# A change to a kernel

A Trainium2 kernel in raw Bass. Each change is traced through the code before it is run; then its result is given, and at the end why.

## The inputs

From the reference program:

~~~python
kernel_name = 'mk_audio_tower_d4_tok_audfeat512_r4_869778'
~~~

The reference program's inputs, by name, type and shape:

~~~text
x: float32 [4, 750, 128]
L0_tok_W: float32 [128, 640]
L0_tok_b: float32 [128]
L0_tok_gamma: float32 [128]
L0_tok_beta: float32 [128]
L0_attn_W_qkv: float32 [128, 256]
L0_attn_gn_qkv_scale: float32 [256]
L0_attn_gn_qkv_bias: float32 [256]
L0_attn_rel_emb: float32 [32, 511]
L0_attn_gn_out_scale: float32 [128]
L0_attn_gn_out_bias: float32 [128]
L0_ffn_rc_w1: float32 [128, 128, 3]
L0_ffn_rc_b1: float32 [128]
L0_ffn_rc_w2: float32 [10, 128, 3]
L0_ffn_rc_b2: float32 [10]
L0_ffn_sh_w1: float32 [512, 128, 9]
L0_ffn_sh_b1: float32 [512]
L0_ffn_sh_w2: float32 [128, 512, 1]
L0_ffn_sh_b2: float32 [128]
L0_ffn_e_w1: float32 [10, 128, 512]
L0_ffn_e_b1: float32 [10, 512]
L0_ffn_e_w2: float32 [10, 512, 128]
L0_ffn_e_b2: float32 [10, 128]
L0_ffn_ln_g: float32 [128]
L0_ffn_ln_b: float32 [128]
L1_attn_Wq: float32 [128, 128]
L1_attn_bq: float32 [128]
L1_attn_Wk: float32 [128, 128]
L1_attn_bk: float32 [128]
L1_ffn_attn_w: float32 [128, 1]
L1_ffn_attn_b: float32 [1]
L1_ffn_gate_w: float32 [128, 8]
L1_ffn_gate_b: float32 [8]
L1_ffn_w1: float32 [8, 128, 512]
L1_ffn_b1: float32 [8, 512]
L1_ffn_w2: float32 [8, 512, 128]
L1_ffn_b2: float32 [8, 128]
L2_attn_W1: float32 [128, 10]
L2_attn_W2: float32 [10, 128]
L2_ffn_router_w: float32 [128, 8]
L2_ffn_router_b: float32 [8]
L2_ffn_Wi: float32 [8, 128, 512]
L2_ffn_Wh: float32 [8, 128, 512]
L2_ffn_b: float32 [8, 512]
L2_ffn_Wo: float32 [8, 128, 128]
L2_ffn_bo: float32 [8, 128]
L3_attn_Wl: float32 [16, 128, 128]
L3_attn_bl: float32 [16, 128]
L3_attn_Wq: float32 [16, 128, 32]
L3_attn_Wk: float32 [16, 128, 32]
L3_attn_Wv: float32 [16, 128, 32]
L3_attn_Wo: float32 [128, 512]
L3_attn_bo: float32 [128]
L3_ffn_Wg: float32 [128, 8]
L3_ffn_W1: float32 [8, 128, 512]
L3_ffn_b1: float32 [8, 512]
L3_ffn_W2: float32 [8, 512, 128]
L3_ffn_b2: float32 [8, 128]
L3_ffn_ln_g: float32 [128]
L3_ffn_ln_b: float32 [128]
L3_ffn_out_g: float32 [128]
L3_ffn_out_b: float32 [128]
~~~

## The kernel

This version passes the check below. Parts that the changes do not touch are left out, as marked.

~~~python
from contextlib import ExitStack
import numpy as np
import concourse.bass as bass
from concourse import mybir
ALU = mybir.AluOpType
ACT = mybir.ActivationFunctionType
AX = mybir.AxisListType
F32 = mybir.dt.float32
BF16 = mybir.dt.bfloat16
U32 = mybir.dt.uint32
F32R = mybir.dt.float32r
P = 128
B = 4
S_IN = 750
CONTEXT = 5
# ... lines 16 to 22 stand in the diff
LEAD = 8
ZW = LEAD + B * LP
BANK = 512
class Chain:
    def __init__(self, eng, sem, turn=0, per_turn=0):
        self.eng, self.sem, self.base, self.per_turn, self.n = eng, sem, turn * per_turn, per_turn, 0
    def link(self, ins):
        self.n += 1
        ins.then_inc(self.sem, 1)
        self.eng.wait_ge(self.sem, self.base + self.n)
    def end(self):
        assert self.n == self.per_turn, (self.n, self.per_turn)
def apart(eng, passed):
    eng.sem_inc(passed, 1)
class Alloc:
# ... lines 38 to 41 left out
    def clear(self):
        if self.used:
            numbers = sorted(s.num for s in self.used)
            first = numbers[0]
            for n, after in zip(numbers, numbers[1:] + [None]):
                if after != n + 1:
                    self.nc.gpsimd.sem_clear(range(first, n + 1))
                    first = after
            self.nc.all_engine_barrier()
    def sb(self, name, shape, dt=F32):
        return self.ctx.enter_context(self.nc.sbuf_tensor(f"{self.stage}_{name}", shape, dt))
    def ps(self, name, shape, dt=F32):
        return self.ctx.enter_context(self.nc.psum_tensor(f"{self.stage}_{name}", shape, dt))
    def sem(self, name):
        self.used.append(self.ctx.enter_context(self.nc.semaphore(f"{self.stage}_{name}")))
        return self.used[-1]
    def sems(self, name, n):
        return [self.sem(f"{name}{i}") for i in range(n)]
def h_chunk(hT, b, half):
    return hT[:, bass.ds(b * L + half * HALF, HALF)]
def z_chunk(zT, b, half, shift=0):
    return zT[:, bass.ds(b * LP + (half * HALF + LEAD + shift), HALF)]
def load_constants(nc, io, K):
# ... lines 65 to 81 stand in the diff
            dve.wait_ge(filled, 3)
def token_conv(nc, io, K):
    hT = K["hT"]
    with ExitStack() as ctx:
        a = Alloc(nc, ctx, "tok")
        x = a.sb("x", [P, B * S_IN])
        w = a.sb("w", [P, CONTEXT, P])
        cols = a.sb("cols", [P, 3])
        stats = a.sb("stats", [P, 2 * B * 6])
# ... lines 91 to 93 left out
        x_in, w_in = a.sem("x_in"), a.sem("w_in")
        conv_done, acc_used, y_done, var_done, sd_done, chain = (a.sem(n) for n in (
            "conv_done", "acc_used", "y_done", "var_done", "sd_done", "chain"))
        block = ctx.enter_context(nc.Block())
        @block.sync
        def _(sp):
            sp.dma_start(w[:], io["tok_w"]).then_inc(w_in, 16)
            sp.dma_start(cols[:], io["tok_cols"]).then_inc(w_in, 16)
# ... lines 102 to 115 left out
        def _(act):
            act.sem_inc(acc_used, 2)
            act.wait_ge(w_in, 32)
            with act.Fori(0, B) as b:
                for half in range(2):
                    act.wait_ge(conv_done, b * 2 + half + 1)
                    nc.scalar.activation(h_chunk(hT, b, half), acc[half][:, 0:HALF], ACT.Relu,
                                         bias=cols[:, 0:1]).then_inc(acc_used, 1)
            act.wait_ge(var_done, 1)
            nc.scalar.activation(s[:, 0:1], mv[:, 1:2], ACT.Sqrt, bias=K["eps5"][:, 0:1]).then_inc(sd_done, 1)
        @block.vector
        def _(dve):
            with dve.Fori(0, B) as b:
                for half in range(2):
                    dve.wait_ge(acc_used, b * 2 + half + 3)
                    nc.vector.bn_stats(stats[:, bass.ds(b * 12 + half * 6, 6)],
                                       h_chunk(hT, b, half)).then_inc(y_done, 1)
            dve.wait_ge(y_done, 2 * B)
            nc.vector.bn_aggr(mv[:], stats[:]).then_inc(var_done, 1)
            dve.wait_ge(var_done, 1)
            dve.wait_ge(sd_done, 1)
            c = Chain(dve, chain)
            c.link(nc.vector.reciprocal(s[:, 1:2], s[:, 0:1]))
            c.link(nc.vector.tensor_tensor(s[:, 2:3], s[:, 1:2], cols[:, 1:2], ALU.mult))
# ... lines 140 to 250 stand in the diff
        a = Alloc(nc, ctx, "tower")
        K = {
# ... lines 253 to 260 stand in the diff
            "eps4": a.sb("eps4", [P, 1]),
        }
        K["iota_d"] = io["iota"]
        load_constants(nc, io, K)
        for n in range(len(STAGES)):
            if n > 0:
                layer_norm(nc, K, f"ln{n}")
            STAGES[n](nc, io, K, scratch)
        written = a.sem("written")
        block = ctx.enter_context(nc.Block())
        @block.sync
        def _(sp):
            sp.dma_start(out, K["hT"][:]).then_inc(written, 16)
# ... lines 274 to 280 left out
REL = 2 * REL_L - 2
FAR = L - 1 - REL
SKEW_TILES = REL // P + 1
SKEW_W = [REL - P * t for t in range(SKEW_TILES)]
SKEW_PAD = [-(-w // P) * P for w in SKEW_W]
SKEW_ROW = BANK + P
# ... lines 287 to 289 left out
def split3(nc, c, parts, src, rest, done):
    c.link(nc.vector.tensor_copy(parts[0], src))
    c.link(nc.vector.tensor_tensor(rest, src, parts[0], ALU.subtract))
# ... lines 293 to 296 left out
def split2(nc, dve, src, masked, hi, lo, high, n):
    nc.vector.tensor_scalar(masked.bitcast(U32), src.bitcast(U32), HIGH_BITS, None, ALU.bitwise_and).then_inc(high, 1)
    dve.wait_ge(high, n)
    nc.vector.tensor_copy(hi, masked)
    return nc.vector.tensor_tensor(lo, src, masked, ALU.subtract)
def three_passes(nc, out, w, x, start, stop):
    terms = ((0, 0), (0, 1), (1, 0))
    for n, (i, j) in enumerate(terms):
        mm = nc.tensor.matmul(out, w[i], x[j], start=(start and n == 0),
                              stop=(stop and n == len(terms) - 1))
    return mm
class GroupNorm:
    def __init__(self, a, name, avg, cols, g_ps, eps):
        self.avg, self.cols, self.g_ps, self.eps = avg, cols, g_ps, eps
        self.passed = a.sem(f"{name}_passed")
        self.stats = a.sb(f"{name}_stats", [P, 12])
        self.work = a.sb(f"{name}_work", [P, 8])
        self.mean_in, self.g_mean, self.spread_in, self.g_var, self.sd_done, self.affine_ready = (
            a.sem(f"{name}_{s}") for s in ("mean_in", "g_mean", "spread_in", "g_var", "sd_done", "affine_ready"))
    LINKS = 6
    def dve(self, nc, dve, c, x, n):
# ... lines 318 to 325 left out
        nc.vector.scalar_tensor_tensor(out=w[:, 3:4], in0=w[:, 2:3], scalar=w[:, 2:3], in1=w[:, 1:2],
                                       op0=ALU.mult, op1=ALU.add).then_inc(self.spread_in, 1)
        dve.wait_ge(self.sd_done, n + 1)
        c.link(nc.vector.reciprocal(w[:, 5:6], w[:, 4:5]))
        c.link(nc.vector.tensor_tensor(w[:, 6:7], w[:, 5:6], self.cols[:, 0:1], ALU.mult))
        c.link(nc.vector.tensor_tensor(w[:, 7:8], w[:, 6:7], g[:, 0:1], ALU.mult))
        nc.vector.tensor_tensor(w[:, 7:8], self.cols[:, 1:2], w[:, 7:8], ALU.subtract).then_inc(self.affine_ready, 1)
# ... lines 333 to 337 left out
    def act(self, nc, act, n):
        act.wait_ge(self.g_var, n + 1)
        nc.scalar.activation(self.work[:, 4:5], self.g_ps[:, 1:2], ACT.Sqrt, bias=self.eps).then_inc(self.sd_done, 1)
def rel_projection(nc, io, K, scratch, v_tok, rel96, relv):
    zT = K["zT"]
    lhs_d, rhs_d = scratch["rel_lhs"], scratch["rel_rhs"]
    with ExitStack() as ctx:
        a = Alloc(nc, ctx, "relproj")
        w = a.sb("w", [P, 2, P])
        cols = a.sb("cols", [P, 2, 2])
# ... lines 348 to 353 left out
        zeros = a.sb("zeros", [P, SKEW_ROW])
# ... lines 355 to 362 left out
        gn = [GroupNorm(a, ("qk", "v")[j], gavg[:], cols[:, j, :], g_ps[j], K["eps4"][:, 0:1]) for j in range(2)]
        x_ps = (qk_ps, v_ps)
        w_in, proj_done, norm_done, split_done, turned, turn_used, chain, filled, stacked, rel_in, rel_split, zeroed, rel_stacked, once = (
            a.sem(n) for n in ("w_in", "proj_done", "norm_done", "split_done", "turned", "turn_used", "chain",
# ... lines 367 to 369 left out
        def _(sp):
            sp.dma_start(w[:], io["rel_w"]).then_inc(w_in, 16)
            sp.dma_start(cols[:], io["rel_gn"]).then_inc(w_in, 16)
# ... lines 373 to 378 left out
            for name in ("rel_bias", "rel_probs"):
                for slot in range(2):
                    for t in range(SKEW_TILES):
                        sp.dma_start(scratch[name][slot, t], zeros[:]).then_inc(zeroed, 16)
# ... lines 383 to 388 left out
            with sp.Fori(0, B) as b:
                sp.wait_ge(split_done, b + 2)
                for s in range(NPART):
                    for row, src in ((s, 0), (s + NPART, 1)):
                        sp.dma_start(lhs_d[bass.ds(b * HEADS0, HEADS0), row * QD:row * QD + QD, :],
                                     parts[src * 64:src * 64 + 64, LEFT_PART[s], :]).then_inc(stacked, 16)
# ... lines 395 to 398 left out
        def _(pe):
            pe.wait_ge(w_in, 64)
            with pe.Fori(0, B) as b:
                pe.wait_ge(norm_done, b * 2 + 2)
                for j in range(2):
                    nc.tensor.matmul(x_ps[j][:, 0:BANK], w[:, j, :], zT[:, bass.ds(b * LP + LEAD, BANK)],
                                     start=True, stop=True)
                    nc.tensor.matmul(x_ps[j][:, BANK:L], w[:, j, :], zT[:, bass.ds(b * LP + (LEAD + BANK), L - BANK)],
# ... lines 407 to 415 left out
        def _(act):
            act.sem_inc(norm_done, 2)
            act.wait_ge(filled, 3)
            with act.Fori(0, B) as b:
# ... lines 420 to 423 left out
                nc.scalar.activation(qk[:, 0:L], qk_ps[:, 0:L], ACT.Identity, bias=gn[0].work[:, 7:8],
# ... lines 425 to 464 left out
        self.first = isinstance(m, int) and self.n == 0
        self.early = isinstance(m, int) and self.n < 2
def rel_attention(nc, io, K, scratch, v_tok, rel96, relv):
    with ExitStack() as ctx:
# ... lines 469 to 472 left out
        bias = [[a.sb(f"bias{i}_{t}", [P, SKEW_W[t]]) for t in range(SKEW_TILES)] for i in range(2)]
# ... lines 474 to 495 left out
        NS, T = SKEW_TILES, TILES
# ... lines 497 to 584 left out
        def _(pe):
# ... lines 586 to 595 left out
            def scores(now, t):
# ... lines 597 to 601 left out
                for c0, c1 in ((0, BANK), (BANK, L)):
                    first = max(c0, L - SKEW_W[t]) if t < NS else L
# ... lines 604 to 675 left out
        def _(act):
# ... lines 677 to 684 left out
            def body(new, now, old):
# ... lines 686 to 689 left out
                for t in range(T):
                    if new is not None and LAG <= t < NS:
                        copy_position(new, old, t)
                    if now is not None:
# ... lines 694 to 698 left out
                        nc.scalar.activation(probs[now.slot][:, t, 0:L], s_ps[t % 2][:, 0:L], ACT.Exp,
                                             bias=nmax[now.slot][:, t:t + 1],
# ... lines 701 to 746 left out
def rel_output(nc, io, K, scratch):
    hT = K["hT"]
    with ExitStack() as ctx:
        a = Alloc(nc, ctx, "relout")
        gavg = a.sb("gavg", [P, P])
        cols = a.sb("cols", [P, 2])
# ... lines 753 to 756 left out
        w_in, scaled, added, chain = (a.sem(n) for n in ("w_in", "scaled", "added", "chain"))
# ... lines 758 to 804 left out
def stage1_layout(f):
# ... lines 806 to 813 left out
    return {
# ... lines 815 to 822 left out
        "relv_col": np.tile(relv[:, REL], HEADS0)[:, None],
# ... lines 824 to 826 left out
HID = 512
HJ = HID // P
def top2_gates(nc, K, a, block, lg, lg_ready, E, gates, pack, pack_ps, packT, gates_d):
# ... lines 830 to 837 left out
    iota_in, found, diff_ready, exp_ready, packed, turned, copied, chain = (a.sem(f"top2_{n}") for n in (
# ... lines 839 to 895 left out
def experts(nc, K, scratch, name, E, kind, weights, b2, gates_d, y, z_parts):
    zT = K["zT"]
    with ExitStack() as ctx:
# ... lines 899 to 939 left out
        def _(pe):
# ... lines 941 to 948 left out
            def first(m, i):
# ... lines 950 to 989 left out
        def _(dve):
# ... lines 991 to 1000 left out
            def gather(m, i):
# ... lines 1002 to 1006 left out
                nc.vector.tensor_tensor(part[:], o_ps[i % 2][:, 0:HALF], gc(s, c), ALU.mult).then_inc(part_done, 1)
                dve.wait_ge(part_done, m * PAIR + (i + 1))
                nc.vector.tensor_tensor(yc(c), yc(c), part[:], ALU.add).then_inc(y_done, 1)
            with dve.Fori(0, E // 2) as m:
                for i in range(PAIR):
                    s = i // NCH
                    if kind == "elu":
                        dve.wait_ge(o_full, m * PAIR + (i + 1))
                        for j in range(HJ):
                            n = m * (PAIR * HJ) + (i * HJ + j + 1)
                            dve.wait_ge(ex_done, n)
                            nc.vector.tensor_scalar(ex[j][:], ex[j][:], 1.0, -1.0, ALU.min, ALU.add).then_inc(low_done, 1)
                            dve.wait_ge(low_done, n)
                            nc.vector.scalar_tensor_tensor(out=hid[i % 2][:, j, :], in0=h_ps[j][:, 0:HALF],
                                                           scalar=w[s][:, 2 * HID + j:2 * HID + j + 1], in1=ex[j][:],
                                                           op0=ALU.add, op1=ALU.max).then_inc(h_done, 1)
# ... lines 1023 to 1030 left out
def conv_router(nc, io, K, gates_d):
    zT = K["zT"]
    with ExitStack() as ctx:
# ... lines 1034 to 1045 left out
        w_in, filled, conv_done, rc_done, l_done, lg_ready = (a.sem(n) for n in (
# ... lines 1047 to 1049 left out
        def _(sp):
            for dst, src in ((w1, "rc_w1"), (w2, "rc_w2"), (b1, "rc_b1"), (b2, "rc_b2")):
                sp.dma_start(dst[:], io[src]).then_inc(w_in, 16)
        @block.tensor
        def _(pe):
            pe.wait_ge(w_in, 64)
            with pe.Fori(0, B) as b:
                for half in range(2):
                    pe.wait_ge(rc_done, b * 2 + half + 1)
                    for k in range(TAPS_R):
                        mm = nc.tensor.matmul(c_ps[half][:, 0:HALF], w1[:, k, :], z_chunk(zT, b, half, k - TAPS_R // 2),
# ... lines 1061 to 1070 left out
        def _(act):
# ... lines 1072 to 1074 left out
            with act.Fori(0, B) as b:
                act.wait_ge(lg_ready, b + 1)
                for half in range(2):
                    act.wait_ge(conv_done, b * 2 + half + 1)
                    nc.scalar.activation(rc[:, 1 + half * HALF:1 + half * HALF + HALF], c_ps[half][:, 0:HALF],
                                         ACT.Gelu, bias=b1[:, 0:1]).then_inc(rc_done, 1)
        @block.vector
        def _(dve):
# ... lines 1083 to 1085 left out
            with dve.Fori(0, B) as b:
                dve.wait_ge(l_done, b + 1)
                nc.vector.tensor_tensor(lg[:, bass.ds(b * TILES, TILES), :], l_ps[:],
                                        b2[:, :].unsqueeze(1).to_broadcast([P, TILES, E0]), ALU.add).then_inc(lg_ready, 1)
        top2_gates(nc, K, a, block, lg, (lg_ready, B + 1), E0, gates, "sum", pack_ps, packT, gates_d)
def shared_conv(nc, io, K, y, z_parts):
    zT = K["zT"]
    with ExitStack() as ctx:
# ... lines 1094 to 1105 left out
        w_in, h_full, h_done, o_full, y_done, part_done, high, w_split = (a.sem(n) for n in (
# ... lines 1107 to 1110 left out
        def _(sp):
            for k in range(TAPS_S):
                sp.dma_start(w1[:, k, :], io["sh_w1"][:, k, :]).then_inc(w1_in[k], 16)
            for dst, src in ((w2, "sh_w2"), (b1, "sh_b1"), (b2, "sh_b2")):
                sp.dma_start(dst[:], io[src]).then_inc(w_in, 16)
        @block.tensor
        def _(pe):
            pe.wait_ge(w_in, 48)
            def first(b, i):
# ... lines 1120 to 1137 left out
            with pe.Fori(0, B) as b:
                first(b, 0)
                first(b, 1)
# ... lines 1141 to 1143 left out
        def _(act):
            act.sem_inc(h_done, HJ)
            act.sem_inc(o_full, 2)
            with act.Fori(0, B) as b:
                for i in range(2):
                    act.wait_ge(o_full, b * 2 + (i + 1))
                    for j in range(HJ):
                        act.wait_ge(h_full, b * (2 * HJ) + (i * HJ + j + 1))
                        nc.scalar.activation(hid[i][:, j, :], h_ps[j][:, 0:HALF], ACT.Silu,
                                             bias=b1[:, j:j + 1]).then_inc(h_done, 1)
        @block.vector
        def _(dve):
# ... lines 1156 to 1162 left out
            with dve.Fori(0, B) as b:
                for i in range(2):
                    dve.wait_ge(y_done, b * 2 + (i + 2))
                    dve.wait_ge(o_full, b * 2 + (i + 3))
                    nc.vector.scalar_tensor_tensor(out=part[:], in0=o_ps[i][:, 0:HALF], scalar=b2[:, 0:1],
                                                   in1=z_chunk(zT, b, i), op0=ALU.add, op1=ALU.add).then_inc(part_done, 1)
                    dve.wait_ge(part_done, b * 2 + (i + 1))
                    nc.vector.tensor_tensor(h_chunk(y, b, i), h_chunk(y, b, i), part[:], ALU.add).then_inc(y_done, 1)
def stage2(nc, io, K, scratch):
    gates_d = nc.dram_tensor("gates0", (E0, B * LP), F32, kind="Internal").ap()
    conv_router(nc, io, K, gates_d)
# ... lines 1174 to 1189 stand in the diff
        "rc_w1": f["L0_ffn_rc_w1"].transpose(1, 2, 0),
        "rc_w2": f["L0_ffn_rc_w2"].transpose(1, 2, 0),
        "rc_b1": f["L0_ffn_rc_b1"][:, None],
        "rc_b2": np.broadcast_to(f["L0_ffn_rc_b2"], (P, E0)),
        "sh_w1": f["L0_ffn_sh_w1"].transpose(1, 2, 0),
        "sh_w2": f["L0_ffn_sh_w2"][:, :, 0].T.reshape(HJ, P, P).transpose(1, 0, 2),
        "sh_b1": f["L0_ffn_sh_b1"].reshape(HJ, P).T,
# ... lines 1197 to 1203 stand in the diff
    zT = K["zT"]
    with ExitStack() as ctx:
        a = Alloc(nc, ctx, name)
        W = E if pack == "sum" else 4 * E
        w = a.sb("w", [P, E])
        bias = a.sb("bias", [P, E])
        lg = a.sb("lg", [P, TOK_TILES, E])
        gates = a.sb("gates", [P, TOK_TILES, W])
# ... lines 1212 to 1214 left out
        w_in, l_done, lg_ready = (a.sem(n) for n in ("w_in", "l_done", "lg_ready"))
        block = ctx.enter_context(nc.Block())
        @block.sync
        def _(sp):
            sp.dma_start(w[:], io[w_name]).then_inc(w_in, 16)
            if b_name:
                sp.dma_start(bias[:], io[b_name]).then_inc(w_in, 16)
        @block.tensor
        def _(pe):
            pe.wait_ge(w_in, 32 if b_name else 16)
            for b in range(B):
                for t in range(TILES):
                    at = LEAD + b * LP + t * P
                    mm = nc.tensor.matmul(l_ps[:, b * TILES + t, :], zT[:, at:at + P], w[:], start=True, stop=True)
            mm.then_inc(l_done, 1)
        @block.vector
        def _(dve):
            dve.wait_ge(l_done, 1)
            if b_name:
                dve.wait_ge(w_in, 32)
                nc.vector.tensor_tensor(lg[:], l_ps[:], bias[:, :].unsqueeze(1).to_broadcast([P, TOK_TILES, E]),
                                        ALU.add).then_inc(lg_ready, 1)
            else:
                nc.vector.tensor_copy(lg[:], l_ps[:]).then_inc(lg_ready, 1)
        top2_gates(nc, K, a, block, lg, (lg_ready, 1), E, gates, pack, pack_ps, packT, gates_d)
def stage8(nc, io, K, scratch):
    gates_d = nc.dram_tensor("gates3", (E3, B * LP), F32, kind="Internal").ap()
# ... lines 1242 to 1248 stand in the diff
            kept = a2.sem("kept")
            block = ctx2.enter_context(nc.Block())
            @block.vector
# ... lines 1252 to 1258 stand in the diff
        with ExitStack() as ctx2:
            a2 = Alloc(nc, ctx2, "resid3")
            done = a2.sem("done")
            block = ctx2.enter_context(nc.Block())
            @block.vector
            def _(dve):
                for b in range(B):
# ... lines 1266 to 1280 stand in the diff
    with ExitStack() as ctx:
        a = Alloc(nc, ctx, name)
        w = a.sb("w", [P, 2, R])
        bias = a.sb("bias", [R, 2])
        zb = a.sb("zb", [P, LP])
        z_tok = a.sb("z_tok", [P, TILES, P])
        qk = [a.sb(f"qk{j}", [R, LP]) for j in range(2)]
        SLOTS, LAG = 3, 2
        probs = [a.sb(f"probs{i}", [P, LP]) for i in range(SLOTS)]
# ... lines 1290 to 1296 left out
        names = ("w_in", "filled", "zb_ready", "p_full", "p_copied", "zt_full", "zt_copied", "s_full", "max_ready", "exp_done",
                 "rs_ready", "scaled", "t_full", "t_copied", "o_full", "o_added", "passed")
        (w_in, filled, zb_ready, p_full, p_copied, zt_full, zt_copied, s_full, max_ready, exp_done,
         rs_ready, scaled, t_full, t_copied, o_full, o_added, passed) = (a.sem(n) for n in names)
# ... lines 1301 to 1303 left out
        def _(sp):
            sp.dma_start(w[:], io[w_name]).then_inc(w_in, 16)
            if b_name:
                sp.dma_start(bias[:], io[b_name]).then_inc(w_in, 16)
        @block.tensor
        def _(pe):
            pe.wait_ge(w_in, 32 if b_name else 16)
            with pe.Fori(0, B) as b:
                pe.wait_ge(zb_ready, b + 1)
                for j in range(2):
                    for half in range(2):
# ... lines 1315 to 1318 left out
                        nc.tensor.matmul(o_ps[half][0:R, 0:HALF], w[:, j, :], zb[:, half * HALF:half * HALF + HALF],
# ... lines 1320 to 1325 left out
                for t in range(T + LAG):
# ... lines 1327 to 1332 left out
                    if t >= LAG:
                        i = t - LAG
                        pe.wait_ge(scaled, b * T + (i + 1))
# ... lines 1336 to 1349 left out
        def copy_turned(eng, copy, b, t):
            eng.wait_ge(t_full, b * T + (t + 1))
            copy(probsT[:, :, t * P:(t + 1) * P], t_ps[:, 0:LP].rearrange("p (j i) -> p j i", j=T)).then_inc(t_copied, 1)
        @block.scalar
        def _(act):
            act.sem_inc(exp_done, 2)
            act.wait_ge(filled, SLOTS + 2)
            with act.Fori(0, B) as b:
                for t in range(T):
                    act.wait_ge(max_ready, b * T + (t + 1))
                    act.wait_ge(t_full, b * T + (t + 1 - SLOTS)) if t >= SLOTS else act.wait_ge(o_full, b * 2 + 2)
                    nc.scalar.activation(probs[t % SLOTS][:, 0:L], s_ps[t % 2][:, 0:L], ACT.Exp, bias=nmax[:, t:t + 1],
                                         accum_out=sums[:, t:t + 1]).then_inc(exp_done, 1)
                    if t >= LAG and t % 2 == 1:
                        copy_turned(act, nc.scalar.copy, b, t - LAG)
                copy_turned(act, nc.scalar.copy, b, T - 1)
        @block.gpsimd
        def _(pool):
            pool.sem_inc(zt_full, 1)
            with pool.Fori(0, B) as b:
                pool.wait_ge(zt_full, b + 1)
                apart(pool, passed)
                nc.gpsimd.tensor_copy(zb[:], zT[:, bass.ds(b * LP + LEAD, LP)]).then_inc(zb_ready, 1)
        @block.vector
        def _(dve):
# ... lines 1375 to 1377 left out
            for x in [p[:, L:LP] for p in probs] + [qk[0][:, L:LP], bias[:] if not b_name else nmax[:]]:
# ... lines 1379 to 1381 left out
            with dve.Fori(0, B) as b:
                for j in range(2):
                    for half in range(2):
                        dve.wait_ge(p_full, b * 4 + (j * 2 + half + 1))
                        nc.vector.tensor_scalar(qk[j][:, half * HALF:half * HALF + HALF], o_ps[half][0:R, 0:HALF],
                                                bias[:, j:j + 1], (scale, 1.0)[j], ALU.add, ALU.mult).then_inc(p_copied, 1)
                dve.wait_ge(zt_full, b + 2)
                nc.vector.tensor_copy(z_tok[:], t_ps[:, 0:LP].rearrange("p (t c) -> p t c", t=T)).then_inc(zt_copied, 1)
                for t in range(T + LAG):
# ... lines 1391 to 1394 left out
                    if 1 <= t <= T:
                        i = t - 1
                        dve.wait_ge(exp_done, b * T + (i + 3))
                        nc.vector.reciprocal(rsum[:, i:i + 1], sums[:, i:i + 1]).then_inc(rs_ready, 1)
                        dve.wait_ge(rs_ready, b * T + (i + 1))
                        p = probs[i % SLOTS][:, 0:L]
                        nc.vector.tensor_scalar(p, p, rsum[:, i:i + 1], None,
                                                ALU.mult).then_inc(scaled, 1)
                    if t >= LAG and t % 2 == 0:
                        copy_turned(dve, nc.vector.tensor_copy, b, t - LAG)
                for half in range(2):
                    dve.wait_ge(o_full, b * 2 + (half + 3))
                    nc.vector.tensor_tensor(h_chunk(hT, b, half), h_chunk(hT, b, half), o_ps[half][:, 0:HALF],
                                            ALU.add).then_inc(o_added, 1)
STAGES[3] = lambda nc, io, K, scratch: dense_attention(nc, io, K, "attn1", P, "attn1_w", "attn1_b", float(P) ** -0.5)
STAGES[5] = lambda nc, io, K, scratch: dense_attention(nc, io, K, "attn2", 10, "attn2_w", None, 512.0 ** -0.5)
def dense_attention_layout(f):
    return {
        "attn1_w": np.stack([f["L1_attn_Wq"], f["L1_attn_Wk"]], 1),
        "attn1_b": np.stack([f["L1_attn_bq"], f["L1_attn_bk"]], 1),
        "attn2_w": np.stack([f["L2_attn_W1"], f["L2_attn_W2"].T], 1),
# ... lines 1416 to 1418 left out
def pooled_gates(nc, io, K, weight_cols, expert_at):
    zT = K["zT"]
    with ExitStack() as ctx:
# ... lines 1422 to 1441 left out
        w_in, s_full, exp_in, exp_done, row_ready, b_full, pooled_ready, g_full, gexp_in, gexp_done, wts_ready, w_full, chain, chain2, filled = (
            a.sem(n) for n in ("w_in", "s_full", "exp_in", "exp_done", "row_ready", "b_full", "pooled_ready", "g_full",
# ... lines 1444 to 1446 left out
        def _(sp):
            for dst, src in ((aw, "pool_w"), (ab, "pool_b"), (gw, "gate1_w"), (gb, "gate1_b")):
                sp.dma_start(dst[:], io[src]).then_inc(w_in, 16)
# ... lines 1450 to 1506 left out
def picked_experts(nc, io, K, weight_cols, expert_at):
    hT, zT = K["hT"], K["zT"]
    with ExitStack() as ctx:
# ... lines 1510 to 1527 left out
        def _(pe):
            def first(n, i):
# ... lines 1530 to 1554 left out
        def _(act):
            def output(q):
# ... lines 1557 to 1560 left out
                nc.scalar.activation(eo[i][:], o_ps[i][:, 0:HALF], ACT.Gelu,
                                     bias=w[n % 2][:, 2 * HID + HJ:2 * HID + HJ + 1]).then_inc(eo_done, 1)
            for q in range(2 * PICKS):
                n, i = q // 2, q % 2
                for j in range(HJ):
                    act.wait_ge(h_full, q * HJ + j + 1)
                    nc.scalar.activation(hid[i][:, j, :], h_ps[j][:, 0:HALF], ACT.Gelu,
                                         bias=w[n % 2][:, 2 * HID + j:2 * HID + j + 1]).then_inc(h_done, 1)
# ... lines 1569 to 1613 left out
def recurrent_experts(nc, io, K, gates_d):
    hT, zT = K["hT"], K["zT"]
    with ExitStack() as ctx:
# ... lines 1617 to 1620 left out
        bias = a.sb("bias", [P, E2, 4])
# ... lines 1622 to 1645 left out
        ITEMS = recurrent_items()
        N = len(ITEMS)
# ... lines 1648 to 1673 left out
        def cols(s, i):
# ... lines 1675 to 1748 left out
        def _(act):
# ... lines 1750 to 1754 left out
            def gates(x):
# ... lines 1756 to 1760 left out
                for y, g in enumerate(gates_of(x)):
# ... lines 1762 to 1764 left out
                    nc.scalar.activation(gate[x % 3][g][:], g_ps[n % RING][:, 0:HALF], ACT.Tanh if g == 2 else ACT.Sigmoid,
                                         bias=b[:, e, g:g + 1]).then_inc(g_read, 1)
# ... lines 1767 to 1779 left out
        def _(dve):
# ... lines 1781 to 1845 left out
            def add(x):
# ... lines 1847 to 1891 left out
HPG = HEADS3 // GROUPS
# ... lines 1893 to 1895 left out
def causal_weights(nc, io, K, merged, wo):
    with ExitStack() as ctx:
# ... lines 1898 to 1907 left out
        w_in, m_full, b_full, m_copied, bv_ready, o_full, shifted, chain = (a.sem(n) for n in (
# ... lines 1909 to 1947 left out
            nc.vector.tensor_scalar(K["hT"][:], K["hT"][:], shift[:, 0:1], None, ALU.add).then_inc(shifted, 1)
            dve.wait_ge(shifted, 1)
            dve.wait_ge(m_copied, GROUPS + 2)
SPANS = ((0, BANK), (BANK, L))
# ... lines 1952 to 1985 left out
def causal_attention(nc, io, K, merged, wo):
    hT, zT = K["hT"], K["zT"]
    with ExitStack() as ctx:
# ... lines 1989 to 2013 left out
        nm_in, moved = a.sems("nm_in", 2), a.sems("moved", 2)
# ... lines 2015 to 2024 left out
        CUTS = [k * L // len(INVERT_AT) for k in range(len(INVERT_AT) + 1)]
# ... lines 2026 to 2079 left out
        def _(pe):
# ... lines 2081 to 2137 left out
            def values(n, j):
# ... lines 2139 to 2144 left out
                for s0, s1 in SPANS:
                    c0 = max(s0, j * P)
# ... lines 2147 to 2153 left out
            def row_sums(n, piece):
                c0, c1 = SPANS[piece]
# ... lines 2156 to 2163 left out
            def output(n, piece):
                c0, c1 = SPANS[piece]
# ... lines 2166 to 2197 left out
        def _(act):
            def empty_qk(n, side, half):
# ... lines 2200 to 2204 left out
                nc.scalar.activation(x[side][:, half * HALF:(half + 1) * HALF], bank[:, 0:HALF], ACT.Identity,
                                     bias=merged[:, g, 3 * P + side:3 * P + side + 1]).then_inc(ring.free(key), 1)
# ... lines 2207 to 2219 left out
            def empty_values(n, piece):
                c0, c1 = SPANS[piece]
# ... lines 2222 to 2225 left out
            def empty_sums(n, piece):
                c0, c1 = SPANS[piece]
# ... lines 2228 to 2269 left out
        def _(dve):
# ... lines 2271 to 2307 left out
            def invert(n, k):
                c0, c1 = CUTS[k], CUTS[k + 1]
                if k == 0:
                    ring.wait_emptied(dve, ("sum", n, 1))
                    ring.wait_emptied(dve, ("sum", n, 0))
                    if n > 0:
                        dve.wait_ge(f_ready, n)
                nc.vector.reciprocal(r[:, c0:c1], su[:, c0:c1]).then_inc(inverted, 1)
# ... lines 2316 to 2321 left out
            def add_output(n, piece):
                c0, c1 = SPANS[piece]
# ... lines 2324 to 2353 left out
def stage7_layout(f):
# ... lines 2355 to 2357 left out
    return {
# ... lines 2359 to 2363 left out
        "causal_masks": np.stack([np.tile(np.where(m, -1e30, 0.0), (1, HPG)) for m in (late, late.T)], 1).astype(np.float32),
# ... lines 2365 to 2367 left out
    io = {
        "ident": np.eye(P, dtype=np.float32),
        "mean_all": np.full((P, P), 1.0 / P, np.float32),
        "center": (np.eye(P) - 1.0 / P).astype(np.float32),
        "avg_rows": np.repeat(np.eye(GROUP_MAX, dtype=np.float32)[None] / P, P, 0),
        "spread_rows": np.repeat(np.eye(GROUP_MAX, dtype=np.float32)[:, :, None], P, 2),
# ... lines 2374 to 2386 left out
    arrays, io = {}, {}
    for name, v in laid_out(inputs).items():
        arrays[f"in_{name}"] = v
        io[name] = nc.dram_tensor(f"in_{name}", v.shape, mybir.dt.from_np(v.dtype), kind="ExternalInput").ap()
# ... lines 2391 to 2395 left out
~~~

## The check

Each version is built for the chip and then run in the instruction-level simulator with its race detector on. The run must end, and the outputs must be finite and agree with the reference within bounds. A version can fail by a data race, a semaphore race, a deadlock, NaN or inf, wrong values, a read of memory that it has not written, or a refusal by the build. The simulator fills memory that was never written with NaN and refuses most reads of bytes that still belong to an earlier tile.

## Change 1, to the kernel above

~~~diff
--- before.py
+++ after.py
@@ -16,7 +16,8 @@
 L = S_IN - CONTEXT + 1
 HALF = L // 2
 CHUNKS = [(b, half) for b in range(B) for half in range(2)]
-LN_GROUPS = ((0, 3), (3, 8))
+SUB_AT = HALF // 2
+SUB = HALF - SUB_AT
 GROUP_MAX = 5
 TILES = -(-L // P)
 LP = TILES * P
@@ -65,17 +66,23 @@
     with ExitStack() as ctx:
         a = Alloc(nc, ctx, "const")
         loaded = a.sem("loaded")
+        cleared = a.sem("cleared")
         filled = a.sem("filled")
         block = ctx.enter_context(nc.Block())
         @block.sync
         def _(sp):
             sp.dma_start(K["ident"][:], io["ident"]).then_inc(loaded, 16)
             sp.dma_start(K["mean_all"][:], io["mean_all"]).then_inc(loaded, 16)
-            for name in ("center", "avg_rows", "spread_rows"):
-                sp.dma_start(K[name][:], io[name]).then_inc(loaded, 16)
-            sp.wait_ge(loaded, 80)
+            sp.dma_start(K["center"][:], io["center"]).then_inc(loaded, 16)
+            sp.wait_ge(cleared, 2)
+            sp.dma_start(K["avg_sel"][:, :, 0:2], io["avg_rows"][:, 0:2, 0:2]).then_inc(loaded, 16)
+            for j in range(4):
+                sp.dma_start(K["spread_sel"][32 * j:32 * j + 2, :, :], io["spread_rows"][0:2, 0:2, :]).then_inc(loaded, 16)
+            sp.wait_ge(loaded, 128)
         @block.vector
         def _(dve):
+            nc.vector.memset(K["avg_sel"][:], 0.0).then_inc(cleared, 1)
+            nc.vector.memset(K["spread_sel"][:], 0.0).then_inc(cleared, 1)
             nc.vector.memset(K["zT"][:], 0.0).then_inc(filled, 1)
             nc.vector.memset(K["eps5"][:], 1e-5).then_inc(filled, 1)
             nc.vector.memset(K["eps4"][:], 1e-4).then_inc(filled, 1)
@@ -140,111 +147,135 @@
             c.link(nc.vector.tensor_tensor(s[:, 3:4], s[:, 2:3], mv[:, 0:1], ALU.mult))
             c.link(nc.vector.tensor_tensor(s[:, 3:4], cols[:, 2:3], s[:, 3:4], ALU.subtract))
             c.link(nc.vector.tensor_scalar(hT[:], hT[:], s[:, 2:3], s[:, 3:4], ALU.mult, ALU.add))
-def layer_norm(nc, K, name, src="hT", affine=None, affine_d=None, add=False):
+def layer_norm(nc, K, name, src="hT", affine_d=None, add=False):
     hT, zT = K["hT"], K["zT"]
-    D, R = 4, 3
+    D, G = 3, 4
+    N = len(CHUNKS)
+    dve_copies = (0, 1, 2, 3, 4)
     def x_chunk(c):
         b, half = CHUNKS[c]
         return z_chunk(zT, b, half) if src == "zT" else h_chunk(hT if src == "hT" else src, b, half)
     with ExitStack() as ctx:
         a = Alloc(nc, ctx, name)
-        N = len(CHUNKS)
         sq = [a.sb(f"sq{i}", [P, HALF]) for i in range(N)]
         dev = [a.sb(f"dev{i}", [P, HALF]) for i in range(N)]
         xn = [a.sb(f"xn{i}", [P, HALF]) for i in range(2)]
-        sd = [a.sb(f"sd{g}", [GROUP_MAX, HALF]) for g in range(2)]
-        rstd = [a.sb(f"rstd{g}", [GROUP_MAX, HALF]) for g in range(2)]
+        sd = [a.sb(f"sd{g}", [P, SUB]) for g in range(N // G)]
+        rstd = [a.sb(f"rstd{g}", [P, SUB]) for g in range(N // G)]
+        spread_sel = K["spread_sel"] if affine_d is None else a.sb("spread_scale", [P, 2, P])
+        beta = None if affine_d is None else a.sb("beta", [P, 1])
         d = [a.ps(f"d{i}", [P, BANK]) for i in range(D)]
-        var = a.ps("var", [GROUP_MAX, BANK])
-        r_ps = [a.ps(f"r_ps{i}", [P, BANK]) for i in range(R)]
-        d_ready, sq_ready, var_ready, sd_ready, rstd_ready, spread, scaled, chain, cols_in, copied = (a.sem(n) for n in (
-            "d_ready", "sq_ready", "var_ready", "sd_ready", "rstd_ready", "spread", "scaled", "chain", "cols_in",
-            "copied"))
+        var = a.ps("var", [P, BANK])
+        r_ps = [a.ps(f"r_ps{i}", [P, BANK]) for i in range(G)]
+        scale_in, beta_in, d_ready, sq_ready, var_ready, sd_ready, rstd_ready, spread, scaled, moved, dve_copied, act_copied = (
+            a.sem(n) for n in ("scale_in", "beta_in", "d_ready", "sq_ready", "var_ready", "sd_ready", "rstd_ready", "spread",
+                               "scaled", "moved", "dve_copied", "act_copied"))
         block = ctx.enter_context(nc.Block())
         @block.sync
         def _(sp):
-            if affine is not None:
-                sp.dma_start(affine[:], affine_d).then_inc(cols_in, 16)
+            if affine_d is not None:
+                sp.dma_start(beta[:], affine_d[1]).then_inc(beta_in, 16)
+                sp.dma_start(spread_sel[:], affine_d[0]).then_inc(scale_in, 16)
+        def wait_copied(eng, c):
+            if c in dve_copies:
+                eng.wait_ge(dve_copied, c + 1)
+            else:
+                eng.wait_ge(act_copied, c - len(dve_copies) + 1)
         @block.tensor
         def _(pe):
             def deviations(c):
                 if c >= D:
-                    pe.wait_ge(copied, c - D + 1)
+                    pe.wait_ge(sq_ready, c - D + 1)
+                    wait_copied(pe, c - D)
                 nc.tensor.matmul(d[c % D][:, 0:HALF], K["center"][:], x_chunk(c), start=True, stop=True).then_inc(d_ready, 1)
-            def variance(g, c):
-                first, end = LN_GROUPS[g]
-                pe.wait_ge(sq_ready, c + 1)
-                if g > 0 and c == first:
+            def variance(g):
+                pe.wait_ge(sq_ready, (g + 1) * G)
+                if g > 0:
                     pe.wait_ge(sd_ready, g)
-                mm = nc.tensor.matmul(var[:, 0:HALF], K["avg_rows"][:, c - first, :], sq[c][:], start=(c == first),
-                                      stop=(c == end - 1))
-                if c == end - 1:
-                    mm.then_inc(var_ready, 1)
-            def spread_row(g, c):
-                first, end = LN_GROUPS[g]
-                if c == first:
-                    pe.wait_ge(rstd_ready, g + 1)
-                if c >= R:
-                    pe.wait_ge(scaled, c - R + 1)
-                n = end - first
-                nc.tensor.matmul(r_ps[c % R][:, 0:HALF], K["spread_rows"][0:n, c - first, :], rstd[g][0:n, :],
-                                 start=True, stop=True).then_inc(spread, 1)
-            for c in range(LN_GROUPS[0][1]):
+                for m in range(2):
+                    for j in range(G):
+                        mm = nc.tensor.matmul(var[32 * j:32 * j + 32, 0:SUB], K["avg_sel"][:, m, :],
+                                              sq[g * G + j][:, m * SUB_AT:m * SUB_AT + SUB], start=(m == 0), stop=(m == 1))
+                mm.then_inc(var_ready, 1)
+            def spread_rows(g):
+                if g == 0 and affine_d is not None:
+                    pe.wait_ge(scale_in, 16)
+                pe.wait_ge(rstd_ready, g + 1)
+                if g > 0:
+                    pe.wait_ge(scaled, g * G)
+                for m in range(2):
+                    for j in range(G):
+                        mm = nc.tensor.matmul(r_ps[j][:, m * SUB_AT:m * SUB_AT + SUB], spread_sel[32 * j:32 * j + 32, m, :],
+                                              rstd[g][32 * j:32 * j + 32, :], start=True, stop=True)
+                        if m == 1:
+                            mm.then_inc(spread, 1)
+            for c in range(0, 5):
                 deviations(c)
-            for c in range(LN_GROUPS[0][1]):
-                variance(0, c)
-            for c in range(D - 1, N - 1):
+            variance(0)
+            for c in range(5, N):
                 deviations(c)
-            variance(1, D - 1)
-            deviations(N - 1)
-            for c in range(D, N):
-                variance(1, c)
-            for g in range(2):
-                for c in range(*LN_GROUPS[g]):
-                    spread_row(g, c)
+            spread_rows(0)
+            variance(1)
+            spread_rows(1)
         @block.scalar
         def _(act):
-            def squares(c0, c1):
-                for c in range(c0, c1):
-                    act.wait_ge(d_ready, c + 1)
-                    nc.scalar.activation(sq[c][:], d[c % D][:, 0:HALF], ACT.Square).then_inc(sq_ready, 1)
-            def copies(c0, c1):
-                for c in range(c0, c1):
-                    nc.scalar.copy(dev[c][:], d[c % D][:, 0:HALF]).then_inc(copied, 1)
+            def squares(c):
+                act.wait_ge(d_ready, c + 1)
+                nc.scalar.activation(sq[c][:], d[c % D][:, 0:HALF], ACT.Square).then_inc(sq_ready, 1)
+            def copies(c):
+                nc.scalar.copy(dev[c][:], d[c % D][:, 0:HALF]).then_inc(act_copied, 1)
             def roots(g):
                 act.wait_ge(var_ready, g + 1)
-                n = LN_GROUPS[g][1] - LN_GROUPS[g][0]
-                nc.scalar.activation(sd[g][0:n, :], var[0:n, 0:HALF], ACT.Sqrt, bias=K["eps5"][0:n, 0:1]).then_inc(sd_ready, 1)
-            squares(0, LN_GROUPS[0][1])
-            copies(0, LN_GROUPS[0][1])
+                nc.scalar.activation(sd[g][:], var[:, 0:SUB], ACT.Sqrt, bias=K["eps5"][:, 0:1]).then_inc(sd_ready, 1)
+            for c in range(0, 5):
+                squares(c)
             roots(0)
-            squares(LN_GROUPS[0][1], D)
-            copies(LN_GROUPS[0][1], D)
-            squares(D, N)
+            for c in range(5, N):
+                squares(c)
+                copies(c)
             roots(1)
-            copies(D, N)
+            if affine_d is not None and not add:
+                act.wait_ge(beta_in, 16)
+                for c, (b, half) in enumerate(CHUNKS):
+                    act.wait_ge(scaled, c + 1)
+                    nc.scalar.activation(z_chunk(zT, b, half), xn[c % 2][:], ACT.Identity, bias=beta[:, 0:1]).then_inc(moved, 1)
         @block.vector
         def _(dve):
-            if affine is not None:
-                dve.wait_ge(cols_in, 16)
-            link = Chain(dve, chain)
-            for g, (first, end) in enumerate(LN_GROUPS):
-                n = end - first
+            def copies(c):
+                dve.wait_ge(d_ready, c + 1)
+                nc.vector.tensor_copy(dev[c][:], d[c % D][:, 0:HALF]).then_inc(dve_copied, 1)
+            def invert(g):
                 dve.wait_ge(sd_ready, g + 1)
-                nc.vector.reciprocal(rstd[g][0:n, :], sd[g][0:n, :]).then_inc(rstd_ready, 1)
-            for c, (b, half) in enumerate(CHUNKS):
+                nc.vector.reciprocal(rstd[g][:], sd[g][:]).then_inc(rstd_ready, 1)
+            def multiply(c):
+                b, half = CHUNKS[c]
+                out = z_chunk(zT, b, half) if affine_d is None else xn[c % 2][:]
+                wait_copied(dve, c)
                 dve.wait_ge(spread, c + 1)
-                x = xn[c % 2][:]
-                out = z_chunk(zT, b, half) if affine is None else x
-                dve.wait_ge(copied, c + 1)
-                nc.vector.tensor_tensor(out, dev[c][:], r_ps[c % R][:, 0:HALF], ALU.mult).then_inc(scaled, 1)
-                if affine is not None:
-                    dve.wait_ge(scaled, c + 1)
-                    out = x if add else z_chunk(zT, b, half)
-                    link.link(nc.vector.tensor_scalar(out, x, affine[:, 0:1], affine[:, 1:2], ALU.mult, ALU.add))
-                    if add:
-                        h = h_chunk(hT, b, half)
-                        link.link(nc.vector.tensor_tensor(h, h, x, ALU.add))
+                if affine_d is not None and c > 1:
+                    dve.wait_ge(moved, c - 1)
+                nc.vector.tensor_tensor(out, dev[c][:], r_ps[c % G][:, 0:HALF], ALU.mult).then_inc(scaled, 1)
+            def add_to_h(c):
+                b, half = CHUNKS[c]
+                h = h_chunk(hT, b, half)
+                dve.wait_ge(scaled, c + 1)
+                nc.vector.scalar_tensor_tensor(h, xn[c % 2][:], beta[:, 0:1], h, ALU.add, ALU.add).then_inc(moved, 1)
+            def finish_chunk(c):
+                multiply(c)
+                if add and c > 0:
+                    add_to_h(c - 1)
+            for c in dve_copies:
+                copies(c)
+            if add:
+                dve.wait_ge(beta_in, 16)
+            invert(0)
+            for c in range(0, 3):
+                finish_chunk(c)
+            invert(1)
+            for c in range(3, N):
+                finish_chunk(c)
+            if add:
+                add_to_h(N - 1)
 STAGES = {}
 def audio_tower(nc, io, out, scratch):
     with ExitStack() as ctx:
@@ -253,8 +284,8 @@
             "ident": a.sb("ident", [P, P]),
             "mean_all": a.sb("mean_all", [P, P]),
             "center": a.sb("center", [P, P]),
-            "avg_rows": a.sb("avg_rows", [P, GROUP_MAX, GROUP_MAX]),
-            "spread_rows": a.sb("spread_rows", [GROUP_MAX, GROUP_MAX, P]),
+            "avg_sel": a.sb("avg_sel", [P, 2, 32]),
+            "spread_sel": a.sb("spread_sel", [P, 2, P]),
             "hT": a.sb("hT", [P, B * L]),
             "zT": a.sb("zT", [P, ZW]),
             "eps5": a.sb("eps5", [P, 1]),
@@ -1174,16 +1205,20 @@
     with ExitStack() as ctx:
         a = Alloc(nc, ctx, "stage2")
         y = a.sb("y", [P, B * L])
-        cols = a.sb("ln_cols", [P, 2])
         z_parts = [a.sb(f"z_part{i}", [P, ZW], F32R)[:] for i in range(2)]
         experts(nc, K, scratch, "moe0", E0, "elu", io["moe0_w"], io["moe0_b2"], gates_d, y, z_parts)
         shared_conv(nc, io, K, y, z_parts)
-        layer_norm(nc, K, "ln_ffn0", src=y, affine=cols, affine_d=io["ln_ffn0"], add=True)
+        layer_norm(nc, K, "ln_ffn0", src=y, affine_d=(io["ln_ffn0_g"], io["ln_ffn0_b"]), add=True)
 STAGES[2] = stage2
 def expert_layout(w1, b1, w2):
     n = w1.shape[0]
     return np.concatenate([w1, w2.reshape(n, HJ, P, P).transpose(0, 2, 1, 3).reshape(n, P, HID),
                            b1.reshape(n, HJ, P).transpose(0, 2, 1)], 2)
+def spread_scale(g):
+    out = np.zeros((P, 2, P), np.float32)
+    for m in range(2):
+        out[m::32, m, :] = g
+    return out
 def stage2_layout(f):
     return {
         "iota": np.broadcast_to(np.arange(16, dtype=np.float32), (P, TOK_TILES, 16)),
@@ -1197,7 +1232,8 @@
         "sh_b2": f["L0_ffn_sh_b2"][:, None],
         "moe0_w": expert_layout(f["L0_ffn_e_w1"], f["L0_ffn_e_b1"], f["L0_ffn_e_w2"]),
         "moe0_b2": f["L0_ffn_e_b2"],
-        "ln_ffn0": np.stack([f["L0_ffn_ln_g"], f["L0_ffn_ln_b"]], 1),
+        "ln_ffn0_g": spread_scale(f["L0_ffn_ln_g"]),
+        "ln_ffn0_b": f["L0_ffn_ln_b"][:, None],
     }
 E3 = 8
 def plain_router(nc, io, K, name, E, w_name, b_name, gates_d, pack):
@@ -1242,7 +1278,6 @@
     with ExitStack() as ctx:
         a = Alloc(nc, ctx, "stage8")
         y = a.sb("y", [P, B * L])
-        cols = a.sb("ln_cols", [P, 2])
         keep = a.sb("keep", [P, B * LP])
         with ExitStack() as ctx2:
             a2 = Alloc(nc, ctx2, "keepz")
@@ -1252,7 +1287,7 @@
             def _(dve):
                 nc.vector.tensor_copy(keep[:], K["zT"][:, LEAD:ZW]).then_inc(kept, 1)
                 dve.wait_ge(kept, 1)
-        layer_norm(nc, K, "ln_in3", affine=cols, affine_d=io["ln_in3"], src="zT")
+        layer_norm(nc, K, "ln_in3", affine_d=(io["ln_in3_g"], io["ln_in3_b"]), src="zT")
         plain_router(nc, io, K, "router3", E3, "wg3", None, gates_d, "sum")
         z_parts = [a.sb(f"z_part{i}", [P, ZW], F32R)[:] for i in range(2)]
         experts(nc, K, scratch, "moe3", E3, ACT.Gelu_apprx_tanh, io["moe3_w"], io["moe3_b2"], gates_d, y, z_parts)
@@ -1266,15 +1301,17 @@
                     yb = y[:, b * L:(b + 1) * L]
                     nc.vector.tensor_tensor(yb, yb, keep[:, b * LP:b * LP + L], ALU.add).then_inc(done, 1)
                 dve.wait_ge(done, B)
-        layer_norm(nc, K, "ln_out3", src=y, affine=cols, affine_d=io["ln_out3"], add=True)
+        layer_norm(nc, K, "ln_out3", src=y, affine_d=(io["ln_out3_g"], io["ln_out3_b"]), add=True)
 STAGES[8] = stage8
 def stage8_layout(f):
     return {
         "wg3": f["L3_ffn_Wg"],
         "moe3_w": expert_layout(f["L3_ffn_W1"], f["L3_ffn_b1"], f["L3_ffn_W2"]),
         "moe3_b2": f["L3_ffn_b2"],
-        "ln_in3": np.stack([f["L3_ffn_ln_g"], f["L3_ffn_ln_b"]], 1),
-        "ln_out3": np.stack([f["L3_ffn_out_g"], f["L3_ffn_out_b"]], 1),
+        "ln_in3_g": spread_scale(f["L3_ffn_ln_g"]),
+        "ln_in3_b": f["L3_ffn_ln_b"][:, None],
+        "ln_out3_g": spread_scale(f["L3_ffn_out_g"]),
+        "ln_out3_b": f["L3_ffn_out_b"][:, None],
     }
 def dense_attention(nc, io, K, name, R, w_name, b_name, scale):
     hT, zT = K["hT"], K["zT"]
~~~

### Trace

1. Hunks in order.
 - Constants: `LN_GROUPS` goes. `SUB_AT = HALF // 2` and `SUB` come in. L = 746, HALF = 373, so SUB_AT = 186 and SUB = 187; TILES = 6, LP = 768.
 - `load_constants`: semaphore `cleared`, two memsets, `avg_sel` and `spread_sel` filled by partial DMAs, wait for 128.
 - `layer_norm`: three `d` banks, one `var` bank, four `r_ps` banks; variance in four quadrants; copies split between DVE and ACT; scale folded into the spread operand; beta added by ACT or DVE.
 - `audio_tower`: `avg_sel` [P, 2, 32] and `spread_sel` [P, 2, P].
 - Stages 2 and 8 with their layouts: `cols` gone, `_g` and `_b` arrays, `spread_scale`.

2. Constant loading. Can a DMA be overwritten by its memset, or land before it? `sp.wait_ge(cleared, 2)` precedes the five partial DMAs, and each memset gives 1, so 2 needs both. `loaded` collects 3 + 1 + 4 = 8 DMAs, 8 * 16 = 128, the whole total. The earlier DMAs write other tensors.

3. Contents. `avg_rows[p, i, k]` is eye(5)/P, so `avg_sel[:, m, m]` = 1/128 and the other 31 columns are 0. `spread_rows[i, m, :]` is eye, so `spread_sel[32j+m, m, :]` = 1 with zeros elsewhere. `out[m::32, m, :] = g` fills the same rows with g across the 128 output columns. Thus r = g * rstd, as the old affine gave. Both formats agree.

4. Variance. For m = 0, j = 0..3, `var[32*j:32*j+32, 0:187]` gets `sq[..][:, 0:187]` with start; then m = 1 adds columns 186..372. Do the four open groups clear each other? The Trainium skill's PSUM page gives the zero region as bank times written quadrants, and each j has its own quadrant. Row 32j holds the first half, row 32j+1 the second, and other rows get 0 from zero columns. All 128 rows are written, so `sd[g][:]` reads nothing stale; sqrt(0 + 1e-5) and its reciprocal are finite.

5. Spreading. `r_ps[j][:, 0:187]`, then `[:, 186:373]`. Column 186 is written twice, both with start, from row 32j at local column 186 and row 32j+1 at local column 0. Both are the variance of column 186, so the value is the same. Row tiles start at 0, 32, 64, 96 and each j has its own bank; two row tiles never write one bank. `spread` rises once per j on the m = 1 matmul, and matmuls complete in order, so `spread >= c + 1` covers both halves.

6. Reuse of `d`. deviations(3) waits `sq_ready >= 1` and `dve_copied >= 1`; deviations(7) waits `sq_ready >= 5` and `dve_copied >= 5`. Chunks 5, 6, 7 are copied by ACT as `act_copied` 1, 2, 3, matching `c - len(dve_copies) + 1`. Both readers of a bank finish before it is rewritten.

7. Deadlock? PE: dev 0..4, variance(0) on sq 4, dev 5..7, spread(0) on rstd 1, variance(1) on sq 8 and sd 1, spread(1) on rstd 2 and scaled 4. ACT: squares 0..4, roots(0), squares and copies 5..7, roots(1). DVE: copies 0..4, invert(0), chunks 0..2, invert(1), chunks 3..7. In the moved-by-ACT case multiply(2) waits `moved >= 1`, which comes after roots(1); roots(1) needs variance(1), which needs no `scaled`. multiply(3) gives scaled 4 before spread(1) matters. The order advances to the end.

8. `xn` has two slots. multiply(2) waits `moved >= 1`, multiply(7) `moved >= 6`. With `add`, add_to_h(5) is issued after multiply(6), giving moved 6. Each add waits `scaled >= c + 1` on its own input. `beta_in` and `scale_in` are separate semaphores, each met by one DMA: PE waits for the scale, and ACT or DVE for beta. Without `affine_d` neither is touched.

9. `ln_in3` reads and overwrites zT. ACT's first zT write waits scaled 1, which waits spread 1, a matmul issued after every deviations(c). In-order PE completion closes it.

10. Space and legality. PSUM is 3 + 1 + 4 = 8 banks, the same total as 4 + 1 + 3, and stages 2 and 8 print only SBUF tensors around the call. SBUF: `sd` and `rstd` shrink to 748 bytes each, `spread_sel` falls from 2560 to 1024; the local scale adds 1024. `scalar_tensor_tensor` has one SBUF scalar and two SBUF tensors starting at partition 0; multiply has only one PSUM input. The last increments have no wait before the block ends, as the printed end of `shared_conv` does before the next block reads `y`; the code of the block end is not printed.

11. Two readers on one bank. For c = 0..4, `squares(c)` on ACT and `copies(c)` on DVE both wait only `d_ready >= c + 1` and read `d[c % D]`. Does anything keep them apart? No printed line does; formerly ACT did both. The PSUM page says reads against reads of one bank and quadrant collide on silicon. In memory order the two are reads of unchanged data, written to different tensors (`sq[c]`, `dev[c]`), so no value depends on their order. Whether the race detector counts a pair of reads as a bank conflict is not shown.

12. Weighing. Values, counts, slots and waits all close. The riskiest new access is the DVE copy of `d[c % D]` beside ACT's Square: against a writer it is closed by `wait_copied(pe, c - D)` with the `sq_ready` wait, but against the other reader it is open. If it is counted, a data race would be met first, on nearly every schedule. With no write in the pair and no other fault found, the forecast leans to a pass, with that doubt kept.

Verdict before the run: it passes the check (chance of passing: 62 in 100).

### Result

The version failed with a data race.

~~~text
PsumBankConflict: PSUM bank conflict (core 0): Activation READ(ln1_d0) and the earlier DVE READ(ln1_d0) both use PSUM bank 0, partitions 0-31, and nothing orders them: the earlier instruction is DVE instruction #20 and engine Activation is only synchronized with DVE instructions through #19.
Prior Instruction I-398 : DVE TensorCopy wait:S[ln1_d_ready]>=1 out=[dt.float32@ln1_dev0_set:[[373, 128], [1, 373]]] in=[dt.float32@ln1_d0_set:[[512, 128], [1, 373]]]  update:S[ln1_dve_copied]++1
Current Instruction I-373 : ACT Activation wait:S[ln1_d_ready]>=1 out=[dt.float32@ln1_sq0_set:[[373, 128], [1, 373]]] in=[dt.float32@ln1_d0_set:[[512, 128], [1, 373]], 0, 1, 0] func=ActivationFunctionType.Square  update:S[ln1_sq_ready]++1
~~~

## Trying a fix

Step 11 found it: `squares(0)`, I-373 on ACT, and `copies(0)`, I-398 on DVE, share `ln1_d0` after `ln1_d_ready` 1. A repair must order the pair; making DVE wait for `sq_ready` keeps the division of copies and cures chunks 0 to 4 together.

~~~diff
--- before.py
+++ after.py
@@ -243,5 +243,5 @@
         def _(dve):
             def copies(c):
-                dve.wait_ge(d_ready, c + 1)
+                dve.wait_ge(sq_ready, c + 1)
                 nc.vector.tensor_copy(dev[c][:], d[c % D][:, 0:HALF]).then_inc(dve_copied, 1)
             def invert(g):
~~~

ACT raises `sq_ready` to c + 1 when Square c has ended, itself after the matmul, so the DVE copy follows both. Square 3 waits for deviations(3), which needs copy 0 and only Square 0, so no cycle arises; chunk 4 follows likewise. Counts and space stay. The remaining risk is a later fault in the spread, affine or stage code that the first layer norm's stop hid, which the trace does not show. Chance of passing: 87 in 100.

The patched version passed the check.

The patched version passes, so the pair is cured and no later stage held a fault that the check meets; it was not run on a chip. For chunks 0 to 4, the DVE copy now waits for the Square of its own chunk, and so for every earlier Square too; it may still run beside a later Square, which reads another bank. `pe.wait_ge(sq_ready, c - D + 1)` is now implied by `wait_copied(pe, c - D)`, since c - D is 0 to 4; it may stay.

## Why change 1 failed

The deciding rule is on the Trainium skill's PSUM page: ScalarE and VectorE accesses to one bank and quadrant collide, reads against reads included. Before the change ACT issued both the squares and `nc.scalar.copy`, so both reads were one engine's own, and the collision is between two engines. On a chip, the page reports an error and mostly wrong data where such reads overlap.

The trace in hindsight. Step 11 stood at the exact pair, asked "Does anything keep them apart?" and answered "No printed line does". It then set this aside because both are "reads of unchanged data", and step 12 leaned to a pass with "no write in the pair". That assumed that a conflict needs a write, against the rule step 11 had itself recalled. The check's words "a data race" do not exclude a bank conflict, and the missing order was already established.

Step 6 holds: both readers finish before the rewrite. It never set the two readers against each other.

To carry over. When a change moves one of two PSUM readers to another engine, look for a wait between the readers themselves, not only between each reader and the next writer: ScalarE and VectorE reads of one bank and quadrant need an order.
